# A change to a kernel

A Trainium2 kernel in raw Bass. Each change is traced through the code before it is run; then its result is given, and at the end why.

## The inputs

The reference program's inputs, by name, type and shape:

~~~text
x: float32 [12500, 128]
src: int32 [212500]
dst: int32 [212500]
edge_type_8: int32 [212500]
L0_gnn_W1_in: float32 [256, 128]
L0_gnn_b1_in: float32 [128]
L0_gnn_W2_in: float32 [128, 128]
L0_gnn_b2_in: float32 [128]
L0_gnn_W1_hid: float32 [256, 128]
L0_gnn_b1_hid: float32 [128]
L0_gnn_W2_hid: float32 [128, 128]
L0_gnn_b2_hid: float32 [128]
L0_gnn_W1_out: float32 [256, 128]
L0_gnn_b1_out: float32 [128]
L0_gnn_W2_out: float32 [128, 128]
L0_gnn_b2_out: float32 [128]
L1_gnn_weights: float32 [8, 128, 128]
~~~

## The kernel

This version passes the check below. Parts that the changes do not touch are left out, as marked.

~~~python
from contextlib import ExitStack
import numpy as np
import concourse.bass as bass
from concourse import mybir
from concourse.alu_op_type import AluOpType as ALU
F32 = mybir.dt.float32
I32 = mybir.dt.int32
BF16 = mybir.dt.bfloat16
ACT = mybir.ActivationFunctionType
AX_X = mybir.AxisListType.X
ACT_ENGINE = mybir.EngineType.Activation
DVE_ENGINE = mybir.EngineType.DVE
P = 128
EPS = 1e-5
BIG = 3.3895313892515355e38
OUT_OF_BLOCK = 256
GT = 4
HG = 4
LG = 2 * HG
CB = 7
SRC_OFF = 2048
SORTED = 1 << 18
SENTINEL = float(2.0 ** 127)
WHY = "the block numbers are clamped to the table when they are made"
def gnn_kernel(nc, x, src, dst, etype, params, w_rel, out):
    N, C = x.shape
    E = dst.shape[0]
    R = w_rel.shape[0]
    assert C == P
    NB = -(-N // P)
    W2P = 2 * P
    NS = NB // 2
    NST = NS + 1
    HT = HG * GT
    NT = -(-((E + NS * (P - 1)) // P) // HT) * HT
    NG = NT // GT
    NL = NG // LG
    OV = NG - NL * LG
    SENT = NT * P
    NQ = -(-NT // P)
    NTP = NQ * P
    ER = -(-(E + 1) // P)
    LC = -(-ER // P)
    ERP = P * LC
    NC = NB // CB
    NBT = NB + 1
    LAST = N - (NB - 1) * P
    NO_BLOCK = (NB + 2) * P
    TAB = (NB + 2) * P + 48 * P
    ROWS = max(q for q in range(1, P + 1) if E % q == 0)
    COLS = E // ROWS
    SC = SORTED // P
    NT2 = -(-((E + NS * (P - 1)) // P) // GT) * GT
    NG2 = NT2 // GT
    LR = 2 * LG
    NL2 = NG2 // LR
    OVER = NG2 - NL2 * LR
    OUT2 = 2 * W2P - 1
    RUNS = SC // P
# ... lines 60 to 62 left out
    TAIL = ERP * P + P - E
    assert TAIL <= N
    dst_pad = nc.dram_tensor("dst_pad", (1 + E + TAIL,), I32).ap()
    src_pad = nc.dram_tensor("src_pad", (E + TAIL,), I32).ap()
    row_two = nc.dram_tensor("row_two", (2, NTP, P), BF16).ap()
    col_end = nc.dram_tensor("col_end", (P, NTP), F32).ap()
    key_s = nc.dram_tensor("key_s", (SORTED + 2,), F32).ap()
    pairs = nc.dram_tensor("pairs", (SORTED, 2), F32).ap()
    col_rel = nc.dram_tensor("col_rel", (P, NTP * 4), F32).ap()
    z_tab = nc.dram_tensor("z_tab", (NB * P * R, P), F32).ap()
    blk_row2 = nc.dram_tensor("blk_row2", (NQ, P), I32).ap()
    b2_rows = nc.dram_tensor("b2_rows", (3, P), F32).ap()
    scan_rows = nc.dram_tensor("scan_rows", (NT * P + 1, P), F32).ap()
    blk_row = nc.dram_tensor("blk_row", (NQ, P), I32).ap()
    tab_b = nc.dram_tensor("tab_b", (NB * P, P), F32).ap()
    with ExitStack() as ctx:
        def sb(name, shape, dt=F32):
            return ctx.enter_context(nc.sbuf_tensor(name, shape, dt))
        def sem(name):
            return ctx.enter_context(nc.semaphore(name))
        ps = ctx.enter_context(nc.psum_tensor("ps", [P, 8, 512], F32))
        flat = ps[:, :, :].rearrange("p b c -> p (b c)")
        agg = sb("agg", [P, NBT * P])
        tab_a = sb("tab_a", [P, TAB])
        blocks = sb("blocks", [1, NTP], I32)
        ident = sb("ident", [P, P])
        iota = sb("iota", [P, P])
        pidx = sb("pidx", [P, 1])
        pidx_up = sb("pidx_up", [P, 1])
        lane_f = sb("lane_f", [P, 1])
        ones = sb("ones", [P, 1])
# ... lines 94 to 108 left out
        WORK = 10240
        work = sb("work", [P, WORK])
        class Area:
            def __init__(self, base, size):
                self.base, self.size, self.at = base, size, 0
            def cut(self, n, dt=F32, parts=P):
                words = n if dt != BF16 else n // 2
                ap = self.base[0:parts, self.at:self.at + words]
                self.at += words
                assert self.at <= self.size, self.at
                return ap if dt == F32 else ap.bitcast(dt)
# ... lines 120 to 180 left out
        two = [a.cut(GT * 2 * P, BF16) for _ in range(LG)]
        locs = [v[:, 0:GT * P] for v in two]
        cuts = [v[:, GT * P:2 * GT * P] for v in two]
        rows = [a.cut(GT * P).rearrange("p (t f) -> p t f", f=P) for _ in range(LG)]
# ... lines 185 to 192 left out
        table = a.cut((NB + 2) * P)
        hot_t = [a.cut(2 * GT * P).rearrange("p (h e) -> p h e", h=2) for _ in range(2)]
        tabs = [a.cut(GT * W2P).rearrange("p (t n) -> p t n", n=W2P) for _ in range(2)]
        a = Area(work, WORK)
# ... lines 197 to 225 left out
        a.at = a_rest
# ... lines 227 to 269 left out
        a.at = a_rest
# ... lines 271 to 277 left out
        def meta_of(k, f, t):
            at = (k % LG * 4 + f) * GT + t
            return meta[k // LG][:, at:at + 1]
# ... lines 281 to 327 left out
        s_g = [sem(f"s_g{k}") for k in range(2)]
        s_hot = sem("s_hot")
        s_p1 = sem("s_p1")
        s_h1 = sem("s_h1")
        s_p2 = sem("s_p2")
        s_scan = sem("s_scan")
# ... lines 334 to 336 left out
        s_zero = sem("s_zero")
        s_lane = sem("s_lane")
        s_tabs = sem("s_tabs")
        s_tick = {e: sem(f"s_tick_{e}") for e in ("pool", "dve", "act", "sp")}
        s_res = sem("s_res")
        s_y = sem("s_y")
        s_dev = sem("s_dev")
        s_inv = sem("s_inv")
        s_scl = sem("s_scl")
        s_kin = sem("s_kin")
        s_key = sem("s_key")
        s_sort = sem("s_sort")
        s_stp = sem("s_stp")
        s_sev = sem("s_sev")
        s_keys = sem("s_keys")
        s_kpad = sem("s_kpad")
        s_kld = sem("s_kld")
        s_rk = sem("s_rk")
        s_rp = sem("s_rp")
        s_pairs = sem("s_pairs")
        s_kwin = sem("s_kwin")
        s_blk2 = sem("s_blk2")
        s_from2 = sem("s_from2")
        s_win2 = [sem(f"s_win2{k}") for k in range(2)]
        s_wv2 = sem("s_wv2")
        s_wt2 = sem("s_wt2")
        s_wo2 = sem("s_wo2")
        s_crs = [sem(f"s_crs{k}") for k in range(2)]
        s_x1t = sem("s_x1t")
        s_x1c = sem("s_x1c")
        s_zp = sem("s_zp")
        s_za = sem("s_za")
        s_zv = sem("s_zv")
        s_zd = [sem(f"s_zd{k}") for k in range(CB)]
        s_acc0 = sem("s_acc0")
        s_cr = [sem(f"s_cr{k}") for k in range(2)]
        s_got = [sem(f"s_got{k}") for k in range(LG)]
        s_wide = sem("s_wide")
        s_off = sem("s_off")
        s_turn = sem("s_turn")
        s_hr = sem("s_hr")
        s_pr = sem("s_pr")
        s_acc = sem("s_acc")
        s_fv = sem("s_fv")
        s_fy = sem("s_fy")
        s_fd = sem("s_fd")
        s_fi = sem("s_fi")
        s_fc = sem("s_fc")
        s_fo = sem("s_fo")
        s_out = [sem(f"s_out{k}") for k in range(4)]
        GP_PAD, GP_ALL = 3, 9
        SLOTS = LG
        PV_CONST = 13
        PV_FULL = PV_CONST + 2
        PV_WIN0 = PV_FULL + 2
        PV_START = PV_WIN0 + 4
        PV_TILES = PV_START + 4
        PV_PAST = PV_TILES + 4
        PV_BLK = PV_PAST + 6
        NW = 17
        WV = 4
        NVC = 4
        RK_ENDS, RK_ROWS, RK_PAIR, RK_FULL, RK_WIN, RK_START, RK_TILES, RK_PAST, RK_BLK = (
            8, 10, 17, 21, 23, 26, 30, 33, 37)
        def stage_rows():
            pairs_at = [("pair", k, j) for k in range(1, 11) for j in reversed(range(k))]
            table = pairs_at + [("sign", 11, 0)] + [("up", 11, j) for j in reversed(range(11))]
            for k in range(12, 19):
                table += [("turn", k, 0)] + [("up", k, b) for b in reversed(range(k - 11))]
                table += [("turn", k, 1)] + [("up", k, j) for j in reversed(range(11))]
            return table
        STAGES = stage_rows()
        TURNS = [u for u, row in enumerate(STAGES) if row[0] == "turn"]
        FIRST_TURN = 15
        def stage_times():
            first = TURNS[0]
            when = {u: 12 + u * (FIRST_TURN * LG - 14) // first for u in range(first)}
            body = FIRST_TURN
            for n, u in enumerate(TURNS):
                when[u] = body * LG
                k = STAGES[u][1]
                many, room, after_it = (k - 11, 7, 2) if n % 2 == 0 else (11, 15, 3)
                for m in range(many):
                    when[u + 1 + m] = (body + 1) * LG + 1 + m * room // many
                body += after_it
            return when, body
        WHEN, SORT_END = stage_times()
        TURN_BODY = {WHEN[u] // LG: n for n, u in enumerate(TURNS)}
        assert SORT_END + 2 < NL
        def plain_before(u):
            return sum(1 for row in STAGES[:u] if row[0] != "turn")
        PLAIN = plain_before(len(STAGES))
        WIN_BODY = 14
        class Lt:
            def __init__(self, l, i, k, d=0):
                self.k = (k - d) % LG
                self.s = self.k % 2
                self.h = self.k // HG
                self.j = self.k % HG
                self.i = i + (k - d) // LG
                self.g = self.i * LG + self.k
                self.G = self.g + l * NG
                self.n = self.i + l * (NL + (1 if self.k < OV else 0))
                self.H = 2 * self.i + self.h
                self.before = HG * self.i + self.k // 2 + l * (NG // 2)
        def loop(eng, first, end):
            return nc.Fori(first, end, engines=[eng.engine], hint_back_edge=True)
        def after(eng, semaphore, value):
            if not (isinstance(value, int) and value <= 0):
                eng.wait_ge(semaphore, value)
        def blocked(ap):
            return ap.rearrange("p (b f) -> p b f", f=P)
        def chunk_of(ap, c):
            return ap[:, bass.ds(c * CB * P, CB * P)]
        def ends_of(c):
            return [endrow[:, b:b + 1] for b in range(c * CB, (c + 1) * CB)]
# ... lines 453 to 477 left out
            def store_edges(i):
                sp.wait_ge(s_wo, i + 1)
                tick()
                for s in range(2):
                    q = 2 * i + s
                    sp.dma_start(row_two[0, q * P:(q + 1) * P, :], loc_b[s]).then_inc(s_store[s], 16)
                    sp.dma_start(row_two[1, q * P:(q + 1) * P, :], cut_b[s]).then_inc(s_store[s], 16)
                    sp.dma_start(col_end[:, q * P:(q + 1) * P], end_o[s]).then_inc(s_store[s], 16)
# ... lines 486 to 498 left out
            def store_b(l, i, s):
                c = 2 * i + s
                sp.wait_ge(s_bf, l * NC + c + 2)
                tick()
                sp.dma_start(tab_b[bass.ds(c * CB * P, CB * P), :].rearrange("(b p) f -> p b f", p=P),
                             bout[s].rearrange("p (b f) -> p b f", f=P)).then_inc(s_bd[s], 16)
# ... lines 505 to 534 left out
                def load_two(i, k):
                    at = Lt(l, i, k)
                    sp.dma_start(two[k].rearrange("p (c e) -> p c e", c=2),
                                 row_two[:, bass.ds(at.g * GT, GT), :].rearrange("c t e -> c (t e)")
                                 .partition_broadcast(P)).then_inc(s_two[k], 16)
                def store_body(i, following, many=LG):
                    for k in range(many):
                        at = Lt(l, i, k)
                        sp.wait_ge(s_h2e, at.G + 3)
                        tick()
                        sp.dma_start(scan_rows[bass.ds(at.g * GT * P, GT * P), :].rearrange("(p t) f -> p t f", t=GT),
                                     h2e[at.s].rearrange("p (t f) -> p t f", f=P)).then_inc(s_st[at.s], 16)
                        then = following(k) if callable(following) else following
                        if then is not None:
                            load_two(then, k)
# ... lines 550 to 566 left out
                def store_key():
                    sp.wait_ge(s_sort, PLAIN)
                    tick()
                    sp.dma_start(key_s[1:1 + SORTED].rearrange("(p c) -> p c", c=SC), sort_b[len(STAGES) % 2]
                                 ).then_inc(s_keys, 16)
                def store_pairs():
                    sp.wait_ge(s_rk, RK_PAIR)
                    tick()
                    sp.dma_start(pairs.rearrange("(p n) f -> p n f", p=P), pair_o).then_inc(s_pairs, 16)
                def store_blocks():
                    sp.wait_ge(s_rk, RK_BLK)
                    tick()
                    with nc.allow_non_contiguous_dma(reason="the tiles' blocks, once"):
                        sp.dma_start(blk_row2.rearrange("q p -> p q"), blk2_i).then_inc(s_blk2, 16)
                def store_rel(n):
                    sp.wait_ge(s_wo2, n + 1)
                    tick()
                    for s in range(2):
                        sp.dma_start(col_rel[:, (2 * n + s) * 4 * P:(2 * n + s + 1) * 4 * P], out2[s]
                                     ).then_inc(s_crs[s], 16)
# ... lines 587 to 628 left out
            def store_z(blk, j, count):
                sp.wait_ge(s_za, count)
                sp.wait_ge(s_zv, count)
                tick()
                sp.dma_start(z_tab[bass.ds(blk * (P * R), P * R), :].rearrange("(p r) f -> p (r f)", r=R), zout[j]
                             ).then_inc(s_zd[j], 16)
            def store_chunk(i, s):
                for j in range(CB):
                    blk = (2 * i + s) * CB + j
                    store_z(blk, j, blk + 3)
# ... lines 639 to 656 left out
            def load_rel(i, h):
                sp.dma_start(meta[h], col_rel[:, bass.ds((i * 2 + h) * (LG * 4 * GT), LG * 4 * GT)]).then_inc(s_cr[h], 16)
# ... lines 659 to 665 left out
            def store_out(c, s):
                sp.wait_ge(s_fo, c + 1)
                tick()
                if isinstance(c, int) and c == NC - 1:
                    sp.dma_start(out[c * CB * P:c * CB * P + (CB - 1) * P, :].rearrange("(b p) f -> p b f", p=P),
                                 blocked(y_out[s][:, 0:(CB - 1) * P])).then_inc(s_out[s], 16)
                    sp.dma_start(out[(NB - 1) * P:N, :], y_out[s][0:LAST, (CB - 1) * P:CB * P]).then_inc(s_out[s], 16)
                else:
                    sp.dma_start(out[bass.ds(c * CB * P, CB * P), :].rearrange("(b p) f -> p b f", p=P),
                                 blocked(y_out[s])).then_inc(s_out[s], 16)
# ... lines 676 to 680 left out
        def _(pool):
# ... lines 682 to 687 left out
            g.iota(iota[:, :], [[1, P]], base=0, channel_multiplier=0, **exact).then_inc(s_gp, 1)
            g.iota(pidx[:, :], [[0, 1]], base=0, channel_multiplier=1, **exact).then_inc(s_gp, 1)
            g.iota(thr_row, [[W2P, NST]], base=0, channel_multiplier=0, **exact).then_inc(s_gp, 1)
            g.iota(thr_col, [[0, 1]], base=0, channel_multiplier=W2P, **exact).then_inc(s_gp, 1)
# ... lines 692 to 707 left out
            def gather_ends(l, c, s):
                if l < 3:
                    pool.wait_ge(s_xt, l * NC + c + 1)
                else:
                    pool.wait_ge(s_res, c + 1)
                for b, rows_at in enumerate(ends_of(c)):
                    g.indirect_dma_start(xin[s][:, b, :], None, scan_rows,
                                         bass.IndirectOffsetOnAxis(ap=rows_at, axis=0)).then_inc(s_g[s], 16)
# ... lines 716 to 725 left out
                def gather_body(i, many=LG):
                    for k in range(many):
                        at = Lt(l, i, k)
                        if at.j == 0:
                            pool.wait_ge(s_idx[at.h], at.n + 1)
                        pool.wait_ge(s_p1, at.G + 1)
                        tick()
                        for t in range(GT):
                            g.indirect_dma_start(rows[k][:, t, :], None, tab_b,
                                                 bass.IndirectOffsetOnAxis(
                                                     ap=idx[at.h][:, at.j * GT + t:at.j * GT + t + 1], axis=0)
                                                 ).then_inc(s_rows[k], 16)
                def key_windows():
                    pool.wait_ge(s_rk, RK_WIN)
                    tick()
                    g.indirect_dma_start(win2_i, None, key_s.rearrange("(a n) -> a n", a=1),
                                         bass.IndirectOffsetOnAxis(ap=at2, axis=1)).then_inc(s_kwin, 16)
                def pair_windows(n):
                    pool.wait_ge(s_pairs, 16)
                    pool.wait_ge(s_from2, n + 1)
                    tick()
                    for s in range(2):
                        g.indirect_dma_start(win2[s].rearrange("p e f -> p (e f)"), None,
                                             pairs.rearrange("n f -> (n f)").rearrange("(a n) -> a n", a=1),
                                             bass.IndirectOffsetOnAxis(ap=from2[s], axis=1)).then_inc(s_win2[s], 16)
# ... lines 751 to 780 left out
            def gather_products(i, many):
                for k in range(many):
                    if k % LG == 0:
                        pool.wait_ge(s_cr[k // LG], 16 * (i + 1))
                    pool.wait_ge(s_pr, i * LR + k + 1)
                    tick()
                    for t in range(GT):
                        g.indirect_dma_start(got[k % LG][:, t, :], None, z_tab,
                                             bass.IndirectOffsetOnAxis(ap=meta_of(k, 0, t).bitcast(I32), axis=0)
                                             ).then_inc(s_got[k % LG], 16)
# ... lines 791 to 794 left out
        def _(pe):
# ... lines 796 to 811 left out
            for r in range(R):
                last = tr(flat[:, 2048 + r * P:2048 + (r + 1) * P], wr_raw[:, r, :], ident[:, :])
            last.then_inc(s_pt, 1)
            def turn_edges(i):
                pe.wait_ge(s_wv, (i + 1) * WV)
                for s in range(2):
                    for f, v in enumerate((src_f[s], end_f[s])):
                        last = tr(ps[:, 4 + s, f * P:(f + 1) * P], v, ident[:, :])
                last.then_inc(s_wt, 1)
            def products(l, i, s, turn=None):
# ... lines 822 to 824 left out
                for b in range(CB):
                    last = mm(flat[:, b * P:(b + 1) * P], xs[s][:, b * P:(b + 1) * P], wd[:, l], start=True, stop=True)
                last.then_inc(s_ta, 1)
                if turn:
                    turn_x(*turn)
                pe.wait_ge(s_bf, cc + 1)
                for b in range(CB):
                    last = mm(flat[:, 1024 + b * P:1024 + (b + 1) * P], xs[s][:, b * P:(b + 1) * P], w1[:, l, 1],
                              start=True, stop=True)
                last.then_inc(s_tb, 1)
            def turn_x(l, i, s, extra=0):
                if l == 0:
                    pe.wait_ge(s_xin[s], 16 * (i + 1) + extra)
                else:
                    pe.wait_ge(s_g[s], 16 * CB * ((l - 1) * (NC // 2) + i + 1))
                for b in range(CB):
                    last = tr(flat[:, 3072 + b * P:3072 + (b + 1) * P], xin[s][:, b, :], ident[:, :])
                last.then_inc(s_xt, 1)
            def step(l, i, k, lo=False, hi=False):
                live = lambda d: not ((lo and k < d) or (hi and k - OV >= d))
                if live(0):
                    at = Lt(l, i, k)
                    pe.wait_ge(s_hot, at.G + 1)
                    pe.wait_ge(s_tabs, at.G + 1)
                    pe.wait_ge(s_h1, at.G + 1)
                    pe.wait_ge(s_rows[at.k], 64 * (at.n + 1))
                    for t in range(GT):
                        to = ps[:, at.s, t * P:(t + 1) * P]
                        mm(to, rows[at.k][:, t, :], ident[:, :], is_transpose=True, start=True, stop=False)
                        for h in range(2):
                            last = mm(to, tabs[at.s][:, t, h * P:(h + 1) * P],
                                      hot_t[at.s][:, h, t * P:(t + 1) * P], start=False, stop=(h == 1))
                    last.then_inc(s_p1, 1)
                if live(1):
                    at = Lt(l, i, k, 1)
                    pe.wait_ge(s_h1, at.G + 3)
                    pe.wait_ge(s_scan, at.G + 1)
                    mm(ps[:, 2 + at.s, :], w2[:, l], h1[at.s], start=True, stop=True).then_inc(s_p2, 1)
# ... lines 863 to 878 left out
            def end_rows():
                pe.wait_ge(s_ec, 3)
                pe.wait_ge(s_h2e, NG + 2)
                for f in range(2):
                    for q in range(NQ):
                        at = f * 2048 + q * P
                        last = tr(flat[:, at:at + P], end_at[:, f, q * P:(q + 1) * P], ident[:, :])
                    last.then_inc(s_et, 1)
                pe.wait_ge(s_er, 3)
# ... lines 888 to 892 left out
            def turn_keys(n, r):
                u = TURNS[n]
                if r == 0:
                    pe.wait_ge(s_sort, plain_before(u))
                if 4 * n + r >= 2:
                    pe.wait_ge(s_sev, 4 * n + r - 1)
                for t in range(4):
                    last = tr(ps[:, 6 + r % 2, t * P:(t + 1) * P], sort_b[u % 2][:, (4 * r + t) * P:(4 * r + t + 1) * P],
                              ident[:, :])
                last.then_inc(s_stp, 1)
# ... lines 903 to 928 left out
            def turn_windows(n):
                pe.wait_ge(s_wv2, 4 * n + 4)
                for s in range(2):
                    for f, of in enumerate((row2[s], loc2[s], inv2[s], neg2[s])):
                        last = tr(ps[:, 6 + s, f * P:(f + 1) * P], of, ident[:, :])
                last.then_inc(s_wt2, 1)
# ... lines 935 to 957 left out
                def plain_bodies(first, end):
                    if first < end:
                        with loop(pe, first, end) as i:
                            for k in range(LG):
                                step(l, i, k)
# ... lines 963 to 994 left out
            def turn_root(i, s):
                c = 2 * i + s
                pe.wait_ge(s_af, 3 * NC + c + 2)
                pe.wait_ge(s_x1c, c + 1)
                for b in range(CB):
                    last = tr(flat[:, 2048 + s * 1024 + b * P:2048 + s * 1024 + (b + 1) * P],
                              agg[:, bass.ds((c * CB + b) * P, P)], ident[:, :])
                last.then_inc(s_x1t, 1)
            wr_cols = wr_t[:, :, :].rearrange("p r j -> p (r j)")
            def relate(i, s, j):
                blk = (2 * i + s) * CB + j
                to = (s + j) % 2 * 1024
                if j == 0:
                    pe.wait_ge(s_x1c, 2 * i + s + 3)
                pe.wait_ge(s_za, blk + 1)
                pe.wait_ge(s_zv, blk + 1)
                by = xt[s][:, j * P:(j + 1) * P]
                mm(flat[:, to:to + 512], by, wr_cols[:, 0:512], start=True, stop=True)
                mm(flat[:, to + 512:to + 1024], by, wr_cols[:, 512:1024], start=True, stop=True).then_inc(s_zp, 1)
            def relate_chunk(i, s, following=True):
                for j in range(CB):
                    if j == 3 and following:
                        turn_root(i + s, 1 - s)
                    relate(i, s, j)
# ... lines 1019 to 1023 left out
            def sum_tiles(i, many):
                for k in range(many):
                    g = i * LR + k
                    pe.wait_ge(s_got[k % LG], 64 * (2 * i + k // LG + 1))
                    pe.wait_ge(s_hr, g + 3)
                    pe.wait_ge(s_acc, GT * g + 1)
                    for t in range(GT):
                        to = k % 4 * (GT * W2P) + t * W2P
                        last = mm(flat[:, to:to + W2P], got[k % LG][:, t, :], hot_r[k % 4][:, t, :], start=True, stop=True)
                    last.then_inc(s_pr, 1)
            with loop(pe, 0, NL2) as i:
# ... lines 1035 to 1037 left out
            for c in range(NC):
                after(pe, s_fv, NC * NVC + (c - 4) * 2 + 1 if c >= 4 else 0)
                for b in range(CB):
                    at = (c * CB + b) * P
                    last = tr(flat[:, c % 4 * 1024 + b * P:c % 4 * 1024 + (b + 1) * P], acc[:, at:at + P], ident[:, :])
                last.then_inc(s_turn, 1)
        @block.scalar
        def _(act):
            tick = lambda: act.sem_inc(s_tick["act"], 1)
            a_ = nc.scalar.activation
            def copy_chunk(l, i, s):
                c = 2 * i + s
                act.wait_ge(s_xt, l * NC + c + 3)
                act.wait_ge(s_tb, l * NC + c + 1)
                tick()
                if l == 0:
                    a_(xs[s], flat[:, 3072:3072 + CB * P], ACT.Copy).then_inc(s_xs, 1)
                else:
                    a_(xs[s], flat[:, 3072:3072 + CB * P], ACT.Relu, bias=b2col[:, l - 1:l]).then_inc(s_xc, 1)
            def b_chunk(l, i, s):
                cc = l * NC + 2 * i + s
                act.wait_ge(s_tb, cc + 3)
                after(act, s_bd[s], 16 * (l * (NC // 2) + i))
                tick()
                a_(bout[s], flat[:, 1024:1024 + CB * P], ACT.Copy).then_inc(s_bf, 1)
            def root_chunk(i, s):
                act.wait_ge(s_y, 2 * i + s + 1)
                tick()
                a_(dev[s], mv[s][:, :, 1], ACT.Sqrt, bias=eps[:, :]).then_inc(s_dev, 1)
            def scale_chunk(i, s):
                c = 2 * i + s
                act.wait_ge(s_scl, c + 1)
                tick()
                for b in range(CB):
                    last = a_(agg[:, bass.ds((c * CB + b) * P, P)], resid[s][:, b * P:(b + 1) * P], ACT.Identity,
                              scale=inv_dev[s][:, b:b + 1], bias=off_dev[s][:, b:b + 1])
                last.then_inc(s_af, 1)
            def copy_root(i, s):
                c = 2 * i + s
                act.wait_ge(s_x1t, c + 1)
                tick()
                a_(xt[s], flat[:, 2048 + s * 1024:2048 + s * 1024 + CB * P], ACT.Copy).then_inc(s_x1c, 1)
            def evict_z(i, s, j):
                blk = (2 * i + s) * CB + j
                to = (s + j) % 2 * 1024
                act.wait_ge(s_zp, blk + 1)
                after(act, s_zd[j], 16 * (2 * i + s))
                tick()
                a_(zout[j][:, 0:512], flat[:, to:to + 512], ACT.Copy).then_inc(s_za, 1)
            def root_step(i, s, root=True, following=True):
                for j in range(CB):
                    if j == 3 and following:
                        copy_root(i + s, 1 - s)
                    if j == 5 and root:
                        root_chunk(i + 1, s)
                    evict_z(i, s, j)
                if root:
                    scale_chunk(i + 1, s)
            def chunk_step(l, i, s, first=False, last=False):
                before = (i, 0) if s == 1 else (i - 1, 1)
                if not first:
                    b_chunk(l, *before)
                if not last:
                    copy_chunk(l, *((i, 1) if s == 0 else (i + 1, 0)))
            def chunks(l):
                copy_chunk(l, 0, 0)
                chunk_step(l, 0, 0, first=True)
                chunk_step(l, 0, 1)
                with loop(act, 1, NC // 2 - 1) as i:
                    for s in range(2):
                        chunk_step(l, i, s)
                chunk_step(l, NC // 2 - 1, 0)
                chunk_step(l, NC // 2 - 1, 1, last=True)
                b_chunk(l, NC // 2 - 1, 1)
            def load_idx(l, i, h, ends=False):
                a_(idx[h], idx_all[:, bass.ds((i * 2 + h) * HT, HT)], ACT.Copy).then_inc(s_idx[h], 1)
                if ends:
                    act.dma_start(end_c[h], col_end[:, bass.ds((i * 2 + h) * HT, HT)]).then_inc(s_endc[h], 16)
            def copy_tables(l, g, s):
                _, blk = nc.values_load_multi_w_load_instructions(
                    blocks[0:1, bass.ds(g * GT, GT)], engines=[ACT_ENGINE], min_val=0, max_val=NS,
                    skip_runtime_bounds_check_because=WHY)
                for t in range(GT):
                    last = a_(tabs[s][:, t, :], table[:, bass.ds(blk[t] * W2P, W2P)], ACT.Copy)
                last.then_inc(s_tabs, 1)
            def step(l, i, k, lo=False, hi=False, following=None, wrap=False, tables=True):
                live = lambda d: not ((lo and k < d) or (hi and k - OV >= d))
                if live(0):
                    at = Lt(l, i, k)
                    act.wait_ge(s_p1, at.G + 1 + SLOTS)
                    act.wait_ge(s_p2, at.G + 1)
                    a_(h1[at.s], ps[:, at.s, :], ACT.Relu).then_inc(s_h1, 1)
                    if tables:
                        copy_tables(l, at.g + 2, at.s)
# ... lines 1132 to 1136 left out
                if live(2):
# ... lines 1138 to 1140 left out
                    a_(h2e[at.s], ps[:, 4 + at.s, :], ACT.Copy).then_inc(s_h2e, 1)
            for q in (s_h1, s_h2e):
                act.sem_inc(q, 2)
            act.sem_inc(s_bf, 1)
            for l in range(3):
                if l == 0:
                    act.wait_ge(s_pv, PV_CONST)
                    act.wait_ge(s_w, NW * 16)
                chunks(l)
# ... lines 1150 to 1173 left out
                if l == 0:
                    for f in range(2):
                        act.wait_ge(s_et, f + 1)
                        last = a_(row_t[:, f, :], flat[:, f * 2048:f * 2048 + NTP], ACT.Copy)
                    last.then_inc(s_er, 3)
            act.sem_inc(s_za, 2)
# ... lines 1180 to 1186 left out
            def offsets_of(i, k):
                if k % LG == 0:
                    act.wait_ge(s_cr[k // LG], 16 * (i + 1))
                act.wait_ge(s_hr, i * LR + k + 1)
                tick()
                for t in range(GT):
                    last = a_(off_r[k % 2][:, t, :], wide, ACT.Abs, bias=meta_of(k, 1, t))
                last.then_inc(s_off, 1)
            def hots_of(i, k):
                act.wait_ge(s_off, i * LR + k + 1)
                act.wait_ge(s_pr, i * LR + k + LG - 3)
                tick()
                for t in range(GT):
                    last = a_(hot_r[k % 4][:, t, :], off_r[k % 2][:, t, :], ACT.Relu,
                              scale=meta_of(k, 3, t), bias=meta_of(k, 2, t))
                last.then_inc(s_hr, 1)
# ... lines 1203 to 1206 left out
            offsets_of(0, 0)
            with loop(act, 0, NL2) as i:
                for k in range(LR):
                    if k + 1 < LR:
                        offsets_of(i, k + 1)
                    else:
                        offsets_of(i + 1, 0)
                    hots_of(i, k)
            for k in range(OVER):
                if k + 1 < OVER:
                    offsets_of(NL2, k + 1)
                hots_of(NL2, k)
            def finish_chunk(c, s):
                act.wait_ge(s_fy, c + 1)
                tick()
                a_(o_dev[s], o_mv[s][:, :, 1], ACT.Sqrt, bias=eps[:, :]).then_inc(s_fd, 1)
            def scale_out(c, s):
                act.wait_ge(s_fc, c + 1)
                after(act, s_out[s], 16 * (c // 4))
                tick()
                for b in range(CB):
                    last = a_(y_out[s][:, b * P:(b + 1) * P], y_in[s][:, b * P:(b + 1) * P], ACT.Identity,
                              scale=o_inv[s][:, b:b + 1], bias=o_off[s][:, b:b + 1])
                last.then_inc(s_fo, 1)
            finish_chunk(0, 0)
            for c in range(NC):
                if c + 1 < NC:
                    finish_chunk(c + 1, (c + 1) % 4)
                scale_out(c, c % 4)
        @block.vector
        def _(dve):
            v = nc.vector
            tick = lambda: dve.sem_inc(s_tick["dve"], 1)
            done = [0]
            def pv(ins):
                done[0] += 1
                ins.then_inc(s_pv, 1)
                dve.wait_ge(s_pv, done[0])
                return done[0]
            dve.wait_ge(s_gp, GP_ALL)
            pv(v.tensor_scalar(ident[:, :], iota[:, :], pidx[:, 0:1], None, ALU.is_equal))
            pv(v.tensor_scalar(upto_mat, iota[:, :], pidx[:, 0:1], None, ALU.is_ge))
            pv(v.tensor_scalar(starts[0], iota[:, :], 1.0, pidx[:, 0:1], ALU.add, ALU.is_equal))
            pv(v.tensor_tensor(step_mat, starts[0], ident[:, :], ALU.subtract))
            pv(v.memset(ones[:, :], 1.0))
            pv(v.memset(ones_b[:, :], 1.0))
            pv(v.tensor_copy(iota_b[:, :], iota[:, :]))
            pv(v.tensor_scalar(lane1[:, :], pidx[:, :], 1.0, None, ALU.add))
            pv(v.memset(eps[:, :], EPS))
            pv(v.memset(zeros[:, :], 0.0))
            pv(v.tensor_scalar(lane_f[:, :], pidx[:, :], 1.0, None, ALU.add))
            pv(v.tensor_scalar(pidx_up[:, :], pidx[:, :], float(P), None, ALU.add))
            assert pv(v.memset(table[:, NB * P:], 0.0)) == PV_CONST
            dve.wait_ge(s_last, 16)
            pv(v.tensor_copy(last_f, last_i))
            for c in range(LC):
                compared = v.tensor_scalar(full[:, c, :], thr_row, last_f[:, c:c + 1], None, ALU.is_gt)
            assert pv(compared) == PV_FULL
            dve.wait_ge(s_pt, 1)
            pv(v.tensor_copy(cnt0, ps[0:NST, 0, 0:1]))
            assert pv(v.tensor_scalar(win_at, cnt0, float(P), 1.0, ALU.mult, ALU.add)) == PV_WIN0
            dve.wait_ge(s_row0, 16)
            pv(v.tensor_copy(win_f, win_i))
            pv(v.tensor_scalar(win_f, win_f, thr_col, None, ALU.is_lt))
            pv(v.tensor_reduce(cnt1, win_f, AX_X, ALU.add))
            assert pv(v.scalar_tensor_tensor(out=start, in0=cnt0, scalar=float(P), in1=cnt1,
                                             op0=ALU.mult, op1=ALU.add)) == PV_START
            dve.wait_ge(s_pt, 2)
            pv(v.tensor_copy(deg_b, ps[0:NS, 1, 0:1]))
            pv(v.tensor_scalar(nt_i, deg_b, float(P - 1), None, ALU.add))
            pv(v.tensor_scalar(nt_i, nt_i, 7, None, ALU.arith_shift_right))
            assert pv(v.tensor_copy(nt_f, nt_i)) == PV_TILES
            dve.wait_ge(s_pt, 3)
            pv(v.tensor_copy(upto, ps[0:NS, 2, 0:1]))
            pv(v.memset(shift2[:, 0:1], 1.0))
            pv(v.scalar_tensor_tensor(out=shift2[:, 1:2], in0=nt_f, scalar=-float(P), in1=deg_b,
                                      op0=ALU.mult, op1=ALU.add))
            assert pv(v.tensor_scalar(past, iota_j, upto, None, ALU.is_ge)) == PV_PAST
            dve.wait_ge(s_pt, 4)
            found = ps[:, 3, 0:2 * NQ].rearrange("p (q f) -> p q f", f=2)
            pv(v.tensor_copy(blk_f, found[:, :, 0]))
            pv(v.tensor_copy(blk_col[:, :], blk_f))
            pv(v.tensor_scalar(base_f, blk_f, float(W2P), None, ALU.mult))
            pv(v.tensor_tensor(from_f, found[:, :, 1], jbase, ALU.add))
            pv(v.tensor_scalar(from_i, from_f, float(E), None, ALU.min))
            assert pv(v.tensor_copy(blk_i, blk_f)) == PV_BLK
            dve.wait_ge(s_w, NW * 16)
            for l in range(3):
                pv(v.tensor_tensor(wd[:, l], w1[:, l, 0], w1[:, l, 1], ALU.subtract))
            v.tensor_scalar(b2neg, b2neg, -1.0, None, ALU.mult).then_inc(s_neg, 1)
            dve.wait_ge(s_pt, 5)
            pv(v.tensor_copy(wr_t[:, :, :].rearrange("p r j -> p (r j)"), flat[:, 2048:2048 + R * P]))
            def windows(i):
                for s in range(2):
                    last = v.tensor_copy(win_from[s], from_i[:, bass.ds(2 * i + s, 1)])
                last.then_inc(s_from, 1)
            def edge_pair(i, last=False):
                n = [0]
                def stage(*parts):
                    for part in parts:
                        for s in range(2):
                            end = part(s)
                    n[0] += 1
                    end.then_inc(s_wv, 1)
                    dve.wait_ge(s_wv, i * WV + n[0])
                    tick()
# ... lines 1313 to 1326 left out
                stage(
                    lambda s: v.tensor_scalar(signs[s], starts[s], -2.0, 1.0, ALU.mult, ALU.add),
                    lambda s: v.tensor_scalar(no_end[s], stops[s], -float(OUT_OF_BLOCK), float(OUT_OF_BLOCK),
                                              ALU.mult, ALU.add))
                for s in range(2):
                    after(dve, s_store[s], 48 * i)
                tick()
                stage(
                    lambda s: v.tensor_tensor(end_f[s], no_end[s], loc_f[s], ALU.max))
                for s in range(2):
                    v.tensor_scalar(cut_b[s], signs[s], BIG, None, ALU.mult)
                    v.tensor_copy(loc_b[s], loc_f[s])
                dve.wait_ge(s_wt, i + 1)
                tick()
                for s in range(2):
                    v.tensor_copy(idx_all[:, (2 * i + s) * P:(2 * i + s + 1) * P], ps[:, 4 + s, 0:P])
                    end = v.tensor_copy(end_o[s], ps[:, 4 + s, P:2 * P])
                end.then_inc(s_wo, 1)
                assert n[0] == WV
            assert NQ == NC
            windows(0)
            for q in (s_scan, s_ends, s_ecol):
                dve.sem_inc(q, 2)
            dve.sem_inc(s_af, 1)
            def guard(l, i, s):
                c = 2 * i + s
                dve.wait_ge(s_xc, (l - 1) * NC + c + 1)
                tick()
                v.tensor_scalar(bad, xs[s], 0.0, 0.0, ALU.mult, ALU.not_equal).then_inc(s_tv, 1)
                dve.wait_ge(s_tv, (l - 1) * NC + c + 1)
                tick()
                v.copy_predicated(xs[s], bad, zeros[:, 0:1].to_broadcast([P, CB * P])).then_inc(s_xs, 1)
            def add_bias(l, i, s):
                v.tensor_tensor(blocked(chunk_of(table, 2 * i + s)), blocked(flat[:, 0:CB * P]),
                                b1row[:, l:l + 1, :].to_broadcast([P, CB, P]), ALU.add).then_inc(s_af, 1)
            def first_sums(i, s):
                dve.wait_ge(s_ta, 2 * i + s + 1)
                tick()
                add_bias(0, i, s)
            def table_step(l, i, s, last=False):
                cc = l * NC + 2 * i + s
                dve.wait_ge(s_ta, cc + 1)
                tick()
                add_bias(l, i, s)
                if not last:
                    guard(l, *((i, 1) if s == 0 else (i + 1, 0)))
            def step(l, i, k, lo=False, hi=False):
                live = lambda d: not ((lo and k < d) or (hi and k - OV >= d))
                if live(0):
                    at = Lt(l, i, k)
                    dve.wait_ge(s_two[at.k], 16 * (at.n + 1))
                    dve.wait_ge(s_p1, at.G - 1 + SLOTS)
                    v.tensor_scalar(hot_t[at.s][:, 0, :], locs[at.k], pidx[:, 0:1], None, ALU.is_equal)
                    v.tensor_scalar(hot_t[at.s][:, 1, :], locs[at.k], pidx_up[:, 0:1], None, ALU.is_equal
                                    ).then_inc(s_hot, 1)
                    if l == 0:
                        if at.j == 0:
                            dve.wait_ge(s_endc[at.h], 16 * (at.n + 1))
                            dve.wait_ge(s_found, at.G + 1)
                            tick()
                            v.tensor_scalar(end_up, end_c[at.h], float(P), -float(P), ALU.is_ge, ALU.mult
                                            ).then_inc(s_lane, 1)
                            for f, side in enumerate((ALU.is_lt, ALU.is_ge)):
                                v.tensor_scalar(lanes[at.h][:, :, f], end_c[at.h], float(P), lane_f[:, 0:1], side, ALU.mult)
                            dve.wait_ge(s_lane, 2 * at.H + 1)
                            tick()
                            v.tensor_tensor(end_lo[at.h], end_c[at.h], end_up, ALU.add).then_inc(s_lane, 1)
                            dve.wait_ge(s_lane, 2 * at.H + 2)
                            tick()
                        dve.wait_ge(s_found, at.G + 1)
                        for t in range(GT):
                            col = at.j * GT + t
                            last = v.tensor_scalar(ends[at.s][:, t, :], iota_b[:, :], end_lo[at.h][:, col:col + 1], None,
                                                   ALU.is_equal)
                        last.then_inc(s_ends, 1)
                if live(2):
                    at = Lt(l, i, k, 2)
                    dve.wait_ge(s_p2, at.G + 3)
                    dve.wait_ge(s_p3, at.G + 1)
                    dve.wait_ge(s_scan, at.G + 2)
                    v.tensor_tensor_scan(scan[at.s], cuts[at.k], ps[:, 2 + at.s, :],
                                         scan[1 - at.s][:, GT * P - 1:GT * P], ALU.min, ALU.max).then_inc(s_scan, 1)
                    if l == 0 and at.j == HG - 1:
                        dve.wait_ge(s_found, at.G + 3)
                        tick()
                        v.tensor_copy(end_at[:, :, bass.ds((at.i * 2 + at.h) * HT, HT)],
                                      ps[:, 6 + at.h, 0:2 * HT].rearrange("p (t f) -> p f t", f=2)).then_inc(s_ecol, 1)
            def end_rows():
                dve.wait_ge(s_base, 1)
                dve.wait_ge(s_ecol, NG // HG + 2)
                for q in range(NQ):
                    last = v.tensor_scalar(blk_hot[:, q, :], iota[:, 0:NS], blk_col[:, q:q + 1], None, ALU.is_equal)
                last.then_inc(s_ec, 1)
                for f in range(2):
                    last = v.scalar_tensor_tensor(out=row_t[:, f, :], in0=end_at[:, f, :], scalar=0.0, in1=row_base,
                                                  op0=ALU.is_gt, op1=ALU.mult)
                last.then_inc(s_ec, 1)
                dve.wait_ge(s_ec, 2)
                for f in range(2):
                    last = v.scalar_tensor_tensor(out=end_at[:, f, :], in0=end_at[:, f, :], scalar=float(GT),
                                                  in1=row_t[:, f, :], op0=ALU.mult, op1=ALU.add)
                last.then_inc(s_ec, 1)
                dve.wait_ge(s_et, 3)
                rows_at = ps[:, 7, 256:256 + NB]
                v.tensor_scalar(no_edge, rows_at, 0.0, float(SENT + 1), ALU.is_equal, ALU.mult
                                ).then_inc(s_ec, 1)
                dve.wait_ge(s_ec, 4)
# ... lines 1434 to 1437 left out
            def key_work(k):
                if k == 0:
                    dve.wait_ge(s_kin, 48)
                    v.tensor_copy(lane_i, iota[:, :])
                    v.tensor_copy(odd_i, pidx[:, 0:1]).then_inc(s_key, 1)
                    dve.wait_ge(s_key, 1)
                    for b in range(8):
# ... lines 1445 to 1487 left out
            def evict_keys(u, r):
                n = TURNS.index(u)
                _, phase, way = STAGES[u]
                dve.wait_ge(s_stp, 4 * n + r + 1)
                to = sort_b[(u + 1) % 2][:, r * 512:(r + 1) * 512]
                if way == 0:
                    v.tensor_tensor(blocked(to), blocked(ps[:, 6 + r % 2, :]),
                                    masks[:, phase - 12:phase - 11, :].to_broadcast([P, 4, P]), ALU.mult
                                    ).then_inc(s_sev, 1)
                else:
                    v.tensor_copy(to, ps[:, 6 + r % 2, :]).then_inc(s_sev, 1)
            def sort_work(i, k):
                if i == 1 and k < 4:
                    key_work(k)
                for u, when in WHEN.items():
                    if STAGES[u][0] != "turn":
                        if when == i * LG + k:
                            sort_stage(u)
                    elif i * LG + k - when in (2, 4, 6, 8):
                        evict_keys(u, (i * LG + k - when) // 2 - 1)
            ranked = [0]
            def rk(ins):
                ins.then_inc(s_rk, 1)
                ranked[0] += 1
            def rk_wait():
                dve.wait_ge(s_rk, ranked[0])
            def rank_work(i, k):
# ... lines 1515 to 1572 left out
                elif (i, k) == (6, 2):
                    rk_wait()
                    v.tensor_scalar(int_of(thr2_row), iota[:, 0:NST], float(W2P << 17), float(SRC_OFF << 17), ALU.mult, ALU.add)
                    v.tensor_scalar(int_of(thr2_col), pidx[0:NST, :], float(W2P << 17), float(SRC_OFF << 17), ALU.mult, ALU.add)
                    v.tensor_scalar(upto2, iota[:, :], pidx[:, 0:1], None, ALU.is_ge)
                    rk(v.tensor_scalar(step2, iota[:, :], 1.0, pidx[:, 0:1], ALU.add, ALU.is_equal))
                    for q in range(NQ):
                        last = v.tensor_scalar(iota2[:, q * P:(q + 1) * P], iota[0:NS, :], float(q * P), None, ALU.add)
# ... lines 1581 to 1621 left out
                elif (i, k) == (12, 4):
                    dve.wait_ge(s_rp, 6)
                    found2 = ps[:, 7, 0:2 * NQ].rearrange("p (q f) -> p q f", f=2)
                    v.tensor_scalar(jbase2, iota[:, 0:NQ], float(P), pidx[:, 0:1], ALU.mult, ALU.add)
                    rk(v.tensor_copy(blk2_f, found2[:, :, 0]))
                    rk_wait()
# ... lines 1628 to 1642 left out
            def next_windows(n):
                for s in range(2):
                    last = v.tensor_copy(from2[s], from2_i[:, 2 * n + s:2 * n + s + 1])
                last.then_inc(s_from2, 1)
# ... lines 1647 to 1739 left out
            def evict_z(i, s, j):
                blk = (2 * i + s) * CB + j
                to = (s + j) % 2 * 1024 + 512
                dve.wait_ge(s_zp, blk + 1)
                after(dve, s_zd[j], 16 * (2 * i + s))
                tick()
                v.tensor_copy(zout[j][:, 512:1024], flat[:, to:to + 512]).then_inc(s_zv, 1)
            def norm_chunk(i, s, before=None, last=False):
                c = 2 * i + s
# ... lines 1749 to 1751 left out
                def ch(ins):
                    m[0] += 1
                    ins.then_inc(s_fv, 1)
                def chained():
                    dve.wait_ge(s_fv, c * NVC + m[0])
                    tick()
                def evict(j):
                    if before:
                        evict_z(*before, j)
# ... lines 1761 to 1810 left out
            def rel_step(i, k):
                g = i * LR + k
                _, blk = nc.values_load_multi_w_load_instructions(
                    blocks[0:1, bass.ds(g * GT, GT)], engines=[DVE_ENGINE], min_val=0, max_val=NS,
                    skip_runtime_bounds_check_because=WHY)
                dve.wait_ge(s_pr, g + LG + 1)
                tick()
                for t in range(GT):
                    dve.wait_ge(s_acc, GT * g + t + 3 * GT + 1)
                    here = acc[:, bass.ds(blk[t] * W2P, W2P)]
                    of = k % 4 * (GT * W2P) + t * W2P
                    v.tensor_tensor(here, flat[:, of:of + W2P], here, ALU.add).then_inc(s_acc, 1)
            with loop(dve, 0, NL2) as i:
                for k in range(LR):
# ... lines 1825 to 1827 left out
            def sums(c, s):
                m = [0]
                def ch(ins):
                    m[0] += 1
                    ins.then_inc(s_fv, 1)
                    dve.wait_ge(s_fv, NC * NVC + c * 2 + m[0])
                after(dve, s_fo, c - 3)
                dve.wait_ge(s_turn, c + 1)
                ch(v.scalar_tensor_tensor(out=y_in[s], in0=flat[:, c % 4 * 1024:c % 4 * 1024 + CB * P], scalar=0.0,
                                          in1=agg[:, c * CB * P:(c + 1) * CB * P], op0=ALU.max, op1=ALU.add))
                for b in range(CB):
# ... lines 1839 to 1843 left out
            def offsets(c, s):
                dve.wait_ge(s_fd, c + 1)
                v.reciprocal(o_inv[s], o_dev[s]).then_inc(s_fi, 1)
                dve.wait_ge(s_fi, c + 1)
                v.scalar_tensor_tensor(out=o_off[s], in0=o_mv[s][:, :, 0], scalar=-1.0, in1=o_inv[s],
                                       op0=ALU.mult, op1=ALU.mult).then_inc(s_fc, 1)
# ... lines 1850 to 1854 left out
_LAYERS = ("in", "hid", "out")
_INS = ["x", "src", "dst", "edge_type_8"] + [
    f"L0_gnn_{p}_{l}" for l in _LAYERS for p in ("W1", "b1", "W2", "b2")] + ["L1_gnn_weights"]
def kernel(**inputs):
# ... lines 1859 to 1864 left out
    for name in _INS:
        a = _np.ascontiguousarray(inputs[name])
        arrays[f"in_{name}"] = a
        aps[name] = nc.dram_tensor(f"in_{name}", a.shape, _mybir.dt.from_np(a.dtype), kind="ExternalInput").ap()
    n, c = inputs["x"].shape
    out = nc.dram_tensor("out_0", (n, c), _mybir.dt.float32, kind="ExternalOutput").ap()
# ... lines 1871 to 1875 left out
~~~

## The check

Each version is built for the chip and then run in the instruction-level simulator with its race detector on. The run must end, and the outputs must be finite and agree with the reference within bounds. A version can fail by a data race, a semaphore race, a deadlock, NaN or inf, wrong values, a read of memory that it has not written, or a refusal by the build. The simulator fills memory that was never written with NaN and refuses most reads of bytes that still belong to an earlier tile.

## Change 1, to the kernel above

~~~diff
--- before.py
+++ after.py
@@ -386,7 +386,7 @@
         s_out = [sem(f"s_out{k}") for k in range(4)]
         GP_PAD, GP_ALL = 3, 9
         SLOTS = LG
-        PV_CONST = 13
+        PV_CONST = 14
         PV_FULL = PV_CONST + 2
         PV_WIN0 = PV_FULL + 2
         PV_START = PV_WIN0 + 4
@@ -1256,6 +1256,7 @@
             pv(v.memset(zeros[:, :], 0.0))
             pv(v.tensor_scalar(lane_f[:, :], pidx[:, :], 1.0, None, ALU.add))
             pv(v.tensor_scalar(pidx_up[:, :], pidx[:, :], float(P), None, ALU.add))
+            pv(v.memset(flat[:, CB * P:1024], 0.0))
             assert pv(v.memset(table[:, NB * P:], 0.0)) == PV_CONST
             dve.wait_ge(s_last, 16)
             pv(v.tensor_copy(last_f, last_i))
@@ -1376,9 +1377,10 @@
                     at = Lt(l, i, k)
                     dve.wait_ge(s_two[at.k], 16 * (at.n + 1))
                     dve.wait_ge(s_p1, at.G - 1 + SLOTS)
-                    v.tensor_scalar(hot_t[at.s][:, 0, :], locs[at.k], pidx[:, 0:1], None, ALU.is_equal)
-                    v.tensor_scalar(hot_t[at.s][:, 1, :], locs[at.k], pidx_up[:, 0:1], None, ALU.is_equal
-                                    ).then_inc(s_hot, 1)
+                    v.scalar_tensor_tensor(out=hot_t[at.s][:, 0, :], in0=locs[at.k], scalar=pidx[:, 0:1],
+                                           in1=ps[:, at.s, :], op0=ALU.is_equal, op1=ALU.bypass)
+                    v.scalar_tensor_tensor(out=hot_t[at.s][:, 1, :], in0=locs[at.k], scalar=pidx_up[:, 0:1],
+                                           in1=ps[:, at.s, :], op0=ALU.is_equal, op1=ALU.bypass).then_inc(s_hot, 1)
                     if l == 0:
                         if at.j == 0:
                             dve.wait_ge(s_endc[at.h], 16 * (at.n + 1))
~~~

### Trace

1. Hunks.
- Hunk 1: `PV_CONST` 13 to 14; every later `PV_*` constant moves up by one; `s_pv`.
- Hunk 2: one new `pv(v.memset(flat[:, CB * P:1024], 0.0))`, columns 896 to 1023 of `flat`: bank 1, columns 384 to 511.
- Hunk 3: the two VectorE writes of `hot_t[at.s]` become `scalar_tensor_tensor` with a new PSUM input `ps[:, at.s, :]`, bank 0 or 1; waits stay `s_two`, `s_p1`; increment stays `s_hot`.

2. Count on `s_pv`. Old list: ident, upto_mat, starts[0], step_mat, ones, ones_b, iota_b, lane1, eps, zeros, lane_f, pidx_up, table: 13. The new memset makes `table` number 14, so the assert holds. `PV_FULL = PV_CONST + 2` and the rest follow by sum, and `act.wait_ge(s_pv, PV_CONST)` uses the name.

3. The memset. It is a 4-byte write to PSUM by VectorE, legal. Its neighbours are `pv` calls, each waited on. The first printed use of bank 1 is `ps[0:NS, 1, 0:1]` after `s_pt >= 2`, far behind `PV_WIN0` and `PV_START`. The early TensorE lines (796 to 811) are left out and are not judged.

4. Operand legality. `in0=locs` is bf16 SBUF, 512 wide; `in1` is `[P, 512]` fp32; `out` is `GT * P` = 512 wide. One tensor input comes from PSUM; the Trainium skill, PSUM — Partial Sum Buffer, allows one and does not count pointer scalars. `locs` and `pidx` both start at partition 0. What `ALU.bypass` does as `op1` here the Trainium skill does not say; the access pattern names bank `at.s` as read in any case.

5. Are the bytes written before the first read? `products` writes `flat[:, b*P:(b+1)*P]` for b = 0..6, columns 0 to 895: all of bank 0 and columns 0 to 383 of bank 1. The memset covers 384 to 511. Steps G = 0 and 1 read written bytes, provided the chunk phase precedes them (calling lines left out).

6. Does the new read meet TensorE's write of the same bank? `SLOTS` = `LG` = 8. TensorE increments `s_p1` once per step; ScalarE waits `at.G + 1 + SLOTS` for step G, so `s_p1` reads G+9 after step G. VectorE waits `at.G - 1 + SLOTS` = G+7: step G−2 complete, the previous write of this bank. TensorE step G waits `pe.wait_ge(s_hot, at.G + 1)`, raised by the second new instruction. The first has no increment but precedes it on the same FIFO queue, and the old code relied on that increment for both halves of `hot_t`. The read lies between writes G−2 and G: G=2 waits 9, G=9 waits 16. Ordered.

7. Does it meet ScalarE's read of the same bank? ScalarE step g: `act.wait_ge(s_p1, at.G + 1 + SLOTS)`, `act.wait_ge(s_p2, at.G + 1)`, then `a_(h1[at.s], ps[:, at.s, :], ACT.Relu).then_inc(s_h1, 1)`.
- VectorE G=2: `s_p1 >= 9`, reads bank 0, all 128 partitions.
- ScalarE G=0: `s_p1 >= 9`, reads bank 0, all 128 partitions.
- VectorE G=3 and ScalarE G=1: both `s_p1 >= 10`, bank 1.
- Middle, G=20 against 18: both 27, bank 0. The last step of each layer pairs the same way.
The same increment releases both engines onto one bank.

8. Does another wait separate them? VectorE's printed waits before the read: `s_two[at.k]`, `s_p1`, and from its previous step G−1 (with d=2, so at.G = G−3) `s_p2 >= G`, `s_p3`, `s_scan`. ScalarE's own wait shows two advance counts on `s_p2`, so `s_p2 >= G` means the second matmul of step G−3 is done. That matmul waited `s_h1 >= (G−3) + 3`, which with the two advance counts of `act.sem_inc(q, 2)` is ScalarE's Relu G−3: the other bank. Relu G−2 is not covered. `s_two` for step G was loaded eight steps earlier by `load_two`. At G=2 the d=2 part of step 1 is not live at all (`lo and k < d`). In the other direction, the waits printed before ScalarE's Relu G−2 are those on `s_p1` and `s_p2`; `s_p1 >= G+7` carries `s_hot` up to step G−2, not G. No `s_h1` wait is printed in VectorE's `step`.

9. Is read against read a fault? The Trainium skill, PSUM — Partial Sum Buffer, states that two different engines on one bank and quadrant at once raise a collision error, a ScalarE read with a VectorE read included. Bank 0 has that pair unordered from G=2 onward.

10. Values. If `bypass` passes the `is_equal` result, `hot_t` is unchanged; if it does otherwise, values go wrong, but that shows only at the end of the run. `s_hot` still rises once per step, so no wait loses its count.

11. Weighing. Counts, shapes, first-read coverage and the order against TensorE close in steps 2 to 6. The unordered pair of step 7 exists on every schedule and is met in layer 0 at G=2, before any output is compared. A refusal of `bypass` by the build, or a detector that lets two reads pass, remains possible but is not shown by the printed lines. The forecast is a PSUM bank conflict between VectorE's new `in1` read and ScalarE's Relu read of `ps[:, at.s, :]`.

Verdict before the run: it fails with a data race (chance of passing: 33 in 100).

### Result

The version failed with a data race.

~~~text
PsumBankConflict: PSUM bank conflict (core 0): Activation READ(ps) and the earlier DVE READ(ps) both use PSUM bank 0, partitions 0-31, and nothing orders them: the earlier instruction is DVE instruction #283 and engine Activation is only synchronized with DVE instructions through #267.
Prior Instruction I-27720 : DVE TensorScalarPtr out=[dt.float32@tab_a_set+13312:[[18944, 128], [1, 512]]] in=[dt.bfloat16@agg_set+2176:[[25344, 128], [1, 512]], dt.float32@pidx_up_set:[[1, 128], [1, 1]], dt.float32@ps_set:[[4096, 128], [1, 512]]] op0=AluOpType.is_equal reverse0=False op1=AluOpType.bypass reverse1=False apply_transpose=False is_tensor_scalar_addr=False is_scalar_tensor_tensor=True is_tensor_tensor_scan=False negate_second_output=False  update:S[s_hot]++1
Current Instruction I-21832 : ACT Activation wait:S[s_p2]>=1 out=[dt.float32@agg_set+8256:[[12672, 128], [1, 512]]] in=[dt.float32@ps_set:[[4096, 128], [1, 512]], 0, 1, 0] func=ActivationFunctionType.Relu  update:S[s_h1]++1
~~~

## Trying a fix

Steps 7 and 8 found this: DVE #283 is the second `hot_t` read at G=2, and Activation is the Relu at G=0, both on bank 0. The read at G needs Relu G-2 finished, which is `s_h1 >= at.G + 1`, the count TensorE step G already awaits.

~~~diff
--- before.py
+++ after.py
@@ -1378,4 +1378,5 @@
                     dve.wait_ge(s_two[at.k], 16 * (at.n + 1))
                     dve.wait_ge(s_p1, at.G - 1 + SLOTS)
+                    dve.wait_ge(s_h1, at.G + 1)
                     v.scalar_tensor_tensor(out=hot_t[at.s][:, 0, :], in0=locs[at.k], scalar=pidx[:, 0:1],
                                            in1=ps[:, at.s, :], op0=ALU.is_equal, op1=ALU.bypass)
~~~

Two advance counts make `s_h1 >= at.G + 1` cover Relu G-2. The reverse direction is ordered too: Relu G follows the TensorE step that awaited `s_hot` G+1. Relu G-2 needs only earlier TensorE steps, so no cycle shows in the printed lines. The first steps pass on the advance counts. What remains is how `ALU.bypass` treats the value, and left-out ScalarE waits; both look mild. Chance of passing: 82 in 100.

The patched version passed the check.

The run confirms that the patched version passes, with `bypass` and the memset kept; it was not run on a chip. The patch cures the fault: it orders each VectorE read only behind the earlier Relu of its bank. It gives up their overlap. The scan in the same step gains no new dependency, since its `s_p2` wait already covers the second matmul that awaited Relu G-2. The reading of #283 as step G=2 is inferred. No run tested the memset alone. The printed lines show no other place to mend.

## Why change 1 failed

The rule comes from the Trainium skill, PSUM — Partial Sum Buffer: two engines must not use one bank and quadrant at once, even when both only read.

Before the change, VectorE's `step` built `hot_t` from SBUF alone and read neither bank 0 nor bank 1, so its `s_p1` wait had only the reuse of `hot_t` to protect.

A chip would be harmed where the reads overlap: that page reports status 1004 and mostly wrong data for colliding readers (not run on a chip).

The trace in hindsight. Step 7 decided it, with the pair on bank 0 released by one count. Step 8 found no `s_h1` wait, and step 9 gave the rule. These steps hold.

Steps 5, 6 and 8 rested partly on left-out lines: the order of the phases, the advance counts on `s_p1` and `s_p2`, `lo` on the first trip and the callers of `store_body`. Step 8's list omitted the layer-0 waits `s_found`, `s_endc` and `s_lane`; the message shows that they do not order the pair.

The results settle both doubts of step 11: the build accepts `bypass`, and the detector refuses two unordered reads. The patched version keeps `bypass` and the memset with values that pass in the simulator. The trace named no second fault, and none showed.

To carry over. When a change gives an instruction a new PSUM input, even one under `ALU.bypass`, list every other engine that reads or writes that bank in the same 32-partition quadrants and find a semaphore order against each. An order against TensorE's write does not separate a VectorE read from a ScalarE read that the same increment releases.
